# A change to a kernel

A Trainium2 kernel in raw Bass. Each change is traced through the code before it is run; then its result is given, and at the end why.

## The inputs

From the reference program:

~~~python
kernel_name = 'mk_xattn_ffn_d1_seqx_r4_9a0e3e'
~~~

The reference program's inputs, by name, type and shape:

~~~text
x: float32 [1, 2048, 256]
ctx_512: float32 [1, 1601, 128]
L0_xattn_Wq: float32 [256, 256]
L0_xattn_Wkv: float32 [512, 128]
L0_xattn_Wo: float32 [256, 256]
L0_ffn_kernel_router_DE: float32 [256, 8]
L0_ffn_kernel_gating_EDF: float32 [8, 256, 512]
L0_ffn_kernel_up_EDF: float32 [8, 256, 512]
L0_ffn_kernel_down_EFD: float32 [8, 512, 256]
~~~

## The kernel

This version passes the check below. Parts that the changes do not touch are left out, as marked.

~~~python
from contextlib import ExitStack
import struct
import concourse.bass as bass
from concourse import mybir
F32, F32R, BF16 = mybir.dt.float32, mybir.dt.float32r, mybir.dt.bfloat16
ALU = mybir.AluOpType
ACT = mybir.ActivationFunctionType
AX = mybir.AxisListType
P = 128
LN_EPS = 1e-5
CHUNK = 512
QT = CHUNK // P
QUAD = 32
HPG = P // QUAD
K_PARTS = (0, 1, 0, 2, 0, 1)
Q_PARTS = (0, 0, 1, 0, 2, 1)
BLOCKS = len(K_PARTS)
MAX_BANKS = (5, 6, 7)
JOB_BANKS = 5
O_BANK = 4
AHEAD = 28
NORM_SLOT = 30
SPLIT_AT = 7
RECIP_SLOT = 15
TURN_LAG = 5
def positive(value):
    return not isinstance(value, int) or value > 0
def slots_of(v, last):
    steady = not isinstance(v, int)
    has_next = steady or v + 1 < last
    has_after = steady or v + 2 < last
    before = steady or v > 0
    rest = [("max", 1, i) for i in range(AHEAD, 64)] if has_next else [None] * NORM_SLOT
    more = [("max", 2, i) for i in range(AHEAD)] if has_after else []
    spread = [("spread", -1, 0)] if before else []
    turn = [("turn", 1, 0)] if has_next else []
    return rest[:NORM_SLOT] + spread + rest[NORM_SLOT:] + more[:TURN_LAG] + turn + more[TURN_LAG:]
def build(nc, x, ctxT, WqT, WkvT, WoT, router, gating, up, down, out):
    T, D = x.shape
    L, KEYS = ctxT.shape
    E, _, F = gating.shape
    DT = D // P
    FT = F // P
    NTILES = T // P
    NCH = T // CHUNK
    HEADS = 16
    HD = D // HEADS
    G = HEADS // HPG
    UNITS = NCH * G
    KT = -(-KEYS // P)
    LASTK = KEYS - (KT - 1) * P
    KPAD = KEYS + KEYS % 2
    ROWS = BLOCKS * HD
    CROWS = ROWS + 3
    SCALE = float(HD) ** -0.5
    STEP = KEYS // 4
    SLOTS = 66
    MT_HEADS = P // HD
    assert KT % 2 == 1 and L == P and HPG * (HD + 1) <= P and CROWS <= P and UNITS % 4 == 0
    PRO_SLOTS = 64 + 1 + AHEAD
    with ExitStack() as stack:
        def at(name, shape, dt, offset):
            return nc.alloc_sbuf_tensor_at(name, shape, dt, offset=offset)
        def sem(name):
            return stack.enter_context(nc.semaphore(name))
        K_BYTES = G * HPG * KPAD * 2
        Q_BYTES = UNITS * HPG * CHUNK * 2
        V_BYTES = G * KT * P * 4
        VC_BYTES = KT * P * 4
        P_BYTES = 2 * HPG * CHUNK * 4
        O_BYTES = UNITS * CHUNK * 4
# ... lines 72 to 80 left out
        small = [s_at]
        def little(name, shape, dt):
            size = 4 if dt in (F32, F32R) else 2
            for n in shape[1:]:
                size *= n
            small[0] += -small[0] % 32
            t = at(name, shape, dt, small[0])
            small[0] += size
            assert small[0] <= end, name
            return t
        Kst = at("Kst", [P, G * HPG * KPAD], BF16, k_at)
        Qst = at("Qst", [P, UNITS * HPG * CHUNK], BF16, q_at)
        V = at("V", [P, G * KT * P], F32, v_at)
        Vcur = at("Vcur", [P, KT, P], F32, vc_at)
        probs = at("probs", [P, 2, HPG, CHUNK], F32, p_at)
        OT = at("OT", [P, UNITS * CHUNK], F32, o_at)
        xt = at("xt", [P, NCH, QT, D], F32, p_at)
        ctx_sb = at("ctx_sb", [P, KEYS], F32, vc_at)
        Kp = at("Kp", [P, DT, 3, KPAD], BF16, v_at)
# ... lines 100 to 104 left out
        WB = (2 * DT * F + FT * D) * 4
# ... lines 106 to 118 left out
        prod = at("prod", [P, 2, CHUNK], F32, o_at + 2 * FT * CHUNK * 4 + 2 * CHUNK * 4)
        assert wA + 2 * WB <= v_at and DT * T * 4 + 2 * QT * D * 4 <= V_BYTES
        assert 2 * WB + DT * T * 4 <= K_BYTES
        ident = little("ident", [P, P], F32)
# ... lines 123 to 141 left out
        rt2 = little("rt2", [P, DT, 2 * E], F32R)
        iota = little("iota", [P, NTILES, E], F32)
        rbase = o_at + 2 * FT * CHUNK * 4 + 4 * CHUNK * 4
        rn = [rbase]
        def routed(name, shape):
            n = 4
            for k in shape[1:]:
                n *= k
            t = at(name, shape, F32, rn[0])
            rn[0] += n + -n % 32
            assert rn[0] <= s_at
            return t
        W8 = [P, NTILES, E]
        W1 = [P, NTILES, 1]
# ... lines 156 to 165 left out
        ps = stack.enter_context(nc.psum_tensor("ps", [P, 8, CHUNK], F32))
        s_wkv, s_wq, s_ctx = sem("s_wkv"), sem("s_wq"), sem("s_ctx")
        s_x = [sem(f"s_x{j}") for j in range(NCH)]
        s_ident, s_pfill = sem("s_ident"), sem("s_pfill")
        s_stat, s_var, s_sd, s_xn = sem("s_stat"), sem("s_var"), sem("s_sd"), sem("s_xn")
        s_chain = sem("s_chain")
        s_job = sem("s_job")
        s_high, s_rest, s_mid, s_low = sem("s_high"), sem("s_rest"), sem("s_mid"), sem("s_low")
        s_xT, s_v, s_vzero, s_vone = sem("s_xT"), sem("s_v"), sem("s_vzero"), sem("s_vone")
        s_kout = [sem(f"s_kout{mt}") for mt in range(DT)]
        s_qout = [[sem(f"s_qout{j}_{mt}") for mt in range(DT)] for j in range(NCH)]
        s_kin = [sem(f"s_kin{n}") for n in range(3)]
        s_qin = [sem(f"s_qin{mt}") for mt in range(DT)]
        s_qmore = sem("s_qmore")
        s_score, s_prob, s_av, s_vcur = sem("s_score"), sem("s_prob"), sem("s_av"), sem("s_vcur")
# ... lines 181 to 183 left out
        s_osb, s_den, s_rden, s_rrow = sem("s_osb"), sem("s_den"), sem("s_rden"), sem("s_rrow")
        s_acc, s_wo, s_wozero, s_rt = sem("s_acc"), sem("s_wo"), sem("s_wozero"), sem("s_rt")
        s_proj, s_resid, s_n2, s_turn2 = sem("s_proj"), sem("s_resid"), sem("s_n2"), sem("s_turn2")
        s_h2, s_l2, s_rt2, s_logit, s_route = sem("s_h2"), sem("s_l2"), sem("s_rt2"), sem("s_logit"), sem("s_route")
        s_shift, s_exp, s_iota = sem("s_shift"), sem("s_exp"), sem("s_iota")
        s_wraw, s_whi, s_wlo = sem("s_wraw"), sem("s_whi"), sem("s_wlo")
        s_gate, s_up, s_silu, s_prod = sem("s_gate"), sem("s_up"), sem("s_silu"), sem("s_prod")
        s_fhi, s_flo, s_down, s_sum, s_out = sem("s_fhi"), sem("s_flo"), sem("s_down"), sem("s_sum"), sem("s_out")
        kparts = nc.dram_tensor("kparts", [DT, 3, P, KEYS], BF16, kind="Internal").ap()
        qparts = nc.dram_tensor("qparts", [NCH, DT, 3, P, CHUNK], BF16, kind="Internal").ap()
        block = stack.enter_context(nc.Block())
        def prologue_slots():
            ahead = [("max", 1, i) for i in range(AHEAD)]
            return [("max", 0, i) for i in range(64)] + ahead[:TURN_LAG] + [("turn", 0, 0)] + ahead[TURN_LAG:]
        KC = [(k, min(CHUNK, KEYS - k)) for k in range(0, KEYS, CHUNK)]
        def chunk_jobs(j):
            return [("T", j, dt) for dt in range(DT)] + [("Q", j, mt) for mt in range(DT)]
        def key_jobs(mt):
            return [("K", mt, kc) for kc in range(len(KC))]
        early = [("N", 0, 0)] + key_jobs(0) + chunk_jobs(0) + key_jobs(1) + [("N", 1, 0)] + chunk_jobs(1)
        late = []
        for j in range(2, NCH):
            early.append(("N", j, 0))
            late += chunk_jobs(j)
        late += [("V", kt, 0) for kt in range(KT)]
        opening = list(early)
        for n, what in enumerate(prologue_slots()):
            opening.append(what)
            if n % 3 == 2 and late:
                opening.append(late.pop(0))
        assert not late
        jobs = [job for job in opening if job[0] in "KTQV"]
        number = {job: n for n, job in enumerate(jobs)}
        splits = [job for job in jobs if job[0] in "KQ"]
        nth_split = {job: n for n, job in enumerate(splits)}
        turns = [job for job in jobs if job[0] == "T"]
        nth_turn = {job: n for n, job in enumerate(turns)}
        def part(job, p):
            kind, a, b = job
            if kind == "K":
                k0, n = KC[b]
                return Kp[:, a, p, k0:k0 + n]
            return Qp[:, b, p, a * CHUNK:(a + 1) * CHUNK]
        def width(job):
            return KC[job[2]][1] if job[0] == "K" else CHUNK
        def emptied(eng, job):
            if job[0] in "KQ":
                eng.wait_ge(s_rest, nth_split[job] + 1)
            elif job[0] == "T":
                eng.wait_ge(s_xT, nth_turn[job] + 1)
            else:
                eng.wait_ge(s_v, job[1] + 1)
        def keys_of(t):
            return P if t < KT - 1 else LASTK
        def group_of(v):
            return v % G
        def slot_base(v):
            if isinstance(v, int) and v == 0:
                return PRO_SLOTS
            if isinstance(v, int) and v == UNITS - 1:
                return PRO_SLOTS - 1 + (UNITS - 1) * SLOTS - AHEAD
            return v * SLOTS + (PRO_SLOTS - 1)
        def bank_of(v, i):
            first = PRO_SLOTS if isinstance(v, int) and v == 0 else (
                slot_base(v) if isinstance(v, int) else PRO_SLOTS - 1)
            return MAX_BANKS[(first + i) % 3]
        def normalised(eng, u):
            if isinstance(u, int) and u >= UNITS - 2:
                eng.wait_ge(s_free, slot_base(UNITS - 1) + 1 + (u - (UNITS - 2)))
            else:
                eng.wait_ge(s_free, slot_base(u + 1) + (NORM_SLOT + 1))
        def turned(u):
            if isinstance(u, int) and u == 0:
                return 64 + TURN_LAG + 1
            lag = 0 if isinstance(u, int) and u == UNITS - 1 else TURN_LAG
            return (u - 1) * SLOTS + (PRO_SLOTS - 1 + 64 - AHEAD + 1 + lag + 1)
        def each_unit(eng, body):
            body(0, 0)
            with eng.Fori(0, (UNITS - 4) // 2) as pair:
                body(pair * 2 + 1, 1)
                body(pair * 2 + 2, 0)
            for v in range(UNITS - 3, UNITS):
                body(v, v % 2)
        def piece(i):
            c, qt, q = i // 16, i // 4 % 4, i % 4
            return c, qt, q * STEP, STEP if q < 3 else KEYS - 3 * STEP
        def steps(eng, step):
            step(0, 1)
            with eng.Fori(0, E // 2 - 1) as i:
                for k in range(2, 10):
                    step(i, k)
            for k in range(2, 8):
                step(E // 2 - 1, k)
        TOTAL_SLOTS = slot_base(UNITS - 1) + 1
        LAST_BANK, ROUTE_BANK, TURN_BANKS = 7, O_BANK, (5, 6)
        @block.sync
        def _(sp):
            xv = x.rearrange("(j q p) d -> j p q d", j=NCH, p=P)
            sp.dma_start(xt[:, 0], xv[0]).then_inc(s_x[0], 16)
            sp.dma_start(wkv[:], WkvT).then_inc(s_wkv, 16)
            sp.dma_start(ctx_sb[:], ctxT).then_inc(s_ctx, 16)
            sp.dma_start(wq[:], WqT.rearrange("(t p) n -> p t n", p=P)).then_inc(s_wq, 16)
            for j in range(1, NCH):
                sp.dma_start(xt[:, j], xv[j]).then_inc(s_x[j], 16)
            sp.dma_start(rt[:], router.rearrange("(t p) e -> p t e", p=P)).then_inc(s_rt, 16)
            Kv = Kst[:].rearrange("p (h k) -> p h k", k=KPAD)
            Qv = Qst[:].rearrange("p (j h i) -> p j h i", j=NCH, i=CHUNK)
            def keys_out(mt):
                sp.wait_ge(s_low, nth_split[("K", mt, len(KC) - 1)] + 1)
                sp.dma_start(kparts[mt].rearrange("a p k -> p a k"), Kp[:, mt, :, 0:KEYS]).then_inc(s_kout[mt], 16)
            def keys_in(mt, h0, h1, done):
                sp.wait_ge(s_kout[mt], 16)
                for b in range(BLOCKS):
                    sp.dma_start(Kv[b * HD:(b + 1) * HD, mt * MT_HEADS + h0:mt * MT_HEADS + h1, 0:KEYS],
                                 kparts[mt, K_PARTS[b], h0 * HD:h1 * HD].rearrange(
                                     "(h d) k -> d h k", d=HD)).then_inc(done, 16)
            def queries_out(j, mt):
                sp.wait_ge(s_low, nth_split[("Q", j, mt)] + 1)
                sp.dma_start(qparts[j, mt].rearrange("a p i -> p a i"),
                             Qp[:, mt, :, j * CHUNK:(j + 1) * CHUNK]).then_inc(s_qout[j][mt], 16)
            def queries_in(j, mt, done):
                sp.wait_ge(s_qout[j][mt], 16)
                for b in range(BLOCKS):
                    sp.dma_start(Qv[b * HD:(b + 1) * HD, j, mt * MT_HEADS:(mt + 1) * MT_HEADS, :],
                                 qparts[j, mt, Q_PARTS[b]].rearrange("(h d) i -> d h i", d=HD)).then_inc(done, 16)
            keys_out(0)
            keys_in(0, 0, HPG, s_kin[0])
# ... lines 311 to 316 left out
            keys_in(1, 0, MT_HEADS, s_kin[2])
            for j in range(1, NCH):
                for mt in range(DT):
                    queries_out(j, mt)
                for mt in range(DT):
                    queries_in(j, mt, s_qmore)
            def send_crow(v):
                sp.wait_ge(s_cpart, v + 1)
                for p in range(3):
                    row = Qst[ROWS + p:ROWS + p + 1, bass.ds(v * (HPG * CHUNK), HPG * CHUNK)]
                    sp.dma_start(row.rearrange("o (t i) -> o t i", i=P), cpart[:, p, :]).then_inc(s_crow, 16)
            def spread_den(v):
                sp.wait_ge(s_osb, v + 1)
                sp.dma_start(den[:], osb[0:P:QUAD, :].rearrange("c (e i) -> c e i", e=QUAD // HPG)).then_inc(s_den, 16)
                sp.wait_ge(s_rden, v + 1)
                if positive(v):
                    normalised(sp, v - 1)
                sp.dma_start(rrow[:].rearrange("c (e i) -> c e i", e=QUAD // HPG), rden[:]).then_inc(s_rrow, 16)
            send_crow(0)
            def body(v, odd):
                if positive(v):
                    spread_den(v - 1)
                if isinstance(v, int) and v == UNITS - 2:
                    sp.wait_ge(s_score, (UNITS - 2) * KT * HPG)
                    sp.dma_start(acc[:], x.rearrange("(n p) d -> p n d", p=P)).then_inc(s_acc, 16)
# ... lines 342 to 345 left out
                    load_expert(0)
                if not isinstance(v, int) or v + 1 < UNITS:
                    send_crow(v + 1)
            def load_expert(e):
                if positive(e):
                    sp.wait_ge(s_wlo, e)
                sp.dma_start(wraw[:, 0].rearrange("p (t f) -> p t f", f=F),
                             gating.rearrange("e (t p) f -> p (e t) f", p=P)[:, bass.ds(e * DT, DT), :]).then_inc(s_wraw, 16)
                sp.dma_start(wraw[:, 1].rearrange("p (t f) -> p t f", f=F),
                             up.rearrange("e (t p) f -> p (e t) f", p=P)[:, bass.ds(e * DT, DT), :]).then_inc(s_wraw, 16)
                sp.dma_start(wraw[:, 2].rearrange("p (t n) -> p t n", n=D),
                             down.rearrange("e (t p) n -> p (e t) n", p=P)[:, bass.ds(e * FT, FT), :]).then_inc(s_wraw, 16)
            each_unit(sp, body)
            spread_den(UNITS - 1)
            with sp.Fori(1, E) as e:
                load_expert(e)
            for j in range(NCH):
                sp.wait_ge(s_sum, (E - 1) * NTILES + (j + 1) * QT)
                sp.dma_start(out.rearrange("(j q p) d -> j p q d", j=NCH, p=P)[j],
                             acc[:, j * QT:(j + 1) * QT, :]).then_inc(s_out, 16)
            sp.wait_ge(s_out, 16 * NCH)
        @block.gpsimd
        def _(pool):
            pool.memset(ident[:], 0.0).then_inc(s_pfill, 1)
            pool.wait_ge(s_pfill, 1)
            pool.affine_select(out=ident[:], in_=ident[:], compare_op=ALU.not_equal, fill=1.0, base=0,
                               pattern=[[-1, P]], channel_multiplier=1).then_inc(s_ident, 1)
            pool.memset(zeros[:], 0.0).then_inc(s_iota, 1)
            pool.memset(select[:], 1.0).then_inc(s_pfill, 1)
            pool.wait_ge(s_pfill, 2)
            pool.affine_select(out=select[:], in_=select[:], compare_op=ALU.is_ge, fill=0.0, base=0,
                               pattern=[[1, P]], channel_multiplier=-QUAD).then_inc(s_pfill, 1)
            pool.wait_ge(s_pfill, 3)
            pool.affine_select(out=select[:], in_=select[:], compare_op=ALU.is_ge, fill=0.0, base=QUAD - 1,
                               pattern=[[-1, P]], channel_multiplier=QUAD).then_inc(s_ident, 1)
            for k in range(E):
                pool.memset(iota[:, :, k:k + 1], float(k)).then_inc(s_iota, 1)
            two_ones = struct.unpack("<f", struct.pack("<I", 0x3F803F80))[0]
            pool.wait_ge(s_iota, 1 + E)
            pool.wait_ge(s_ident, 2)
            pool.memset(Kst[ROWS:CROWS, :].bitcast(F32), two_ones).then_inc(s_ident, 1)
            pool.wait_ge(s_ident, 3)
            def low(n):
                w = width(splits[n])
                pool.wait_ge(s_mid, n + 1)
                pool.tensor_tensor(part(splits[n], 2), rest[n % 2][:, 0:w], part(splits[n], 1),
                                   ALU.subtract).then_inc(s_low, 1)
            def clear_v(n, g0, g1):
                cols = V[:, g0 * KT * P:g1 * KT * P]
                pool.memset(cols, 0.0).then_inc(s_vzero, 1)
                pool.wait_ge(s_vzero, n)
                pool.memset(cols.rearrange("p (n w) -> p n w", w=QUAD)[:, :, 0:1], 1.0).then_inc(s_vone, 1)
            for n, job in enumerate(splits):
                low(n)
                if job == ("Q", 1, 1):
                    for mt in range(DT):
                        pool.wait_ge(s_kout[mt], 16)
                    clear_v(1, 0, 2)
            pool.wait_ge(s_job, number[("Q", NCH - 1, DT - 1)] + 1)
            clear_v(2, 2, G)
            def copy_v(v, kt):
                n = keys_of(kt)
                if positive(v):
                    pool.wait_ge(s_av, v * KT + (kt + 1 - KT))
                pool.wait_ge(s_v, KT)
                pool.tensor_copy(Vcur[0:n, kt, :],
                                 V[0:n, bass.ds(group_of(v) * (KT * P) + kt * P, P)]).then_inc(s_vcur, 1)
            def split_c(v):
                pool.wait_ge(s_iota, 1)
                pool.wait_ge(s_free, turned(v))
                if positive(v):
                    pool.wait_ge(s_crow, v * 48)
                pool.tensor_tensor(cpart[:, 0, :], negc[:], zeros[0:16, 0].to_broadcast([16, P]), ALU.add).then_inc(s_csplit, 1)
                pool.wait_ge(s_csplit, v * 4 + 1)
# ... lines 420 to 430 left out
            def split_expert(e, half):
                pool.wait_ge(s_wraw, e * 48 + 48)
                if not isinstance(e, int):
                    pool.wait_ge(s_down, e * NTILES - NTILES)
                elif e == 1:
                    pool.wait_ge(s_score, UNITS * KT * HPG)
                pool.tensor_tensor(w_hi[half][:], wraw[:], zeros[:].to_broadcast([P, 3, FT * D]),
                                   ALU.add).then_inc(s_whi, 1)
                pool.wait_ge(s_whi, e + 1)
                pool.tensor_tensor(w_lo[half][:], wraw[:], w_hi[half][:].bitcast(F32),
                                   ALU.subtract).then_inc(s_wlo, 1)
            def body(v, odd):
                if isinstance(v, int) and v == UNITS - 2:
                    pool.wait_ge(s_score, (UNITS - 2) * KT * HPG)
                    pool.memset(wo[:], 0.0).then_inc(s_wozero, 1)
                if isinstance(v, int) and v == UNITS - 1:
                    return
                for kt in range(KT):
                    if kt == SPLIT_AT:
                        split_c(v + 1)
                    copy_v(v + 1, kt)
# ... lines 452 to 458 left out
        def _(act):
            def deviation(j):
                act.wait_ge(s_var, j + 1)
                act.activation(sd[:], ve[:], ACT.Sqrt).then_inc(s_sd, 1)
            def high(job):
                n = nth_split[job]
                act.wait_ge(s_job, number[job] + 1)
                act.copy(part(job, 0), ps[:, number[job] % JOB_BANKS, 0:width(job)]).then_inc(s_high, 1)
            def turned(job):
                _, j, dt = job
                act.wait_ge(s_job, number[job] + 1)
                if j >= 2:
                    act.wait_ge(s_job, number[("Q", j - 2, DT - 1)] + 1)
                act.copy(xnT[j % 2][:, dt, :], ps[:, number[job] % JOB_BANKS, :]).then_inc(s_xT, 1)
            def values(kt):
                n = keys_of(kt)
                job = number[("V", kt, 0)]
                act.wait_ge(s_job, job + 1)
                act.copy(V[0:n, :].rearrange("p (g k c w) -> p k g c w", g=G, k=KT, c=HPG)[:, kt, :, :, 1:1 + HD],
                         ps[0:n, job % JOB_BANKS, 0:D].rearrange("p (g c d) -> p g c d", g=G, c=HPG)).then_inc(s_v, 1)
            def middle(n):
                w = width(splits[n])
                act.wait_ge(s_rest, n + 1)
                act.copy(part(splits[n], 1), rest[n % 2][:, 0:w]).then_inc(s_mid, 1)
            for job in opening:
                if job[0] == "N":
                    deviation(job[1])
                elif job[0] == "T":
                    turned(job)
                elif job[0] == "V":
                    if job[1] == 0:
                        act.wait_ge(s_vone, 2)
                    values(job[1])
                elif job[0] in "KQ":
                    high(job)
                    if nth_split[job] and splits[nth_split[job] - 1] != ("Q", 0, 1):
                        middle(nth_split[job] - 1)
                    if job == ("Q", 0, 1) or job == splits[-1]:
                        middle(nth_split[job])
            def exp(v, t, c, odd):
                n = keys_of(t)
                act.wait_ge(s_score, v * (KT * HPG) + (t * HPG + c + 1))
                if c == 0:
                    used = v * KT + (t - 1)
                    if positive(used):
                        act.wait_ge(s_av, used)
                act.activation(probs[0:n, (t + odd) % 2, c, :], ps[0:n, c, :], ACT.Exp, scale=SCALE).then_inc(s_prob, 1)
            def take_output(v):
                act.wait_ge(s_av, v * KT + KT)
                if positive(v):
                    normalised(act, v - 1)
                act.copy(osb[:], ps[:, O_BANK, :]).then_inc(s_osb, 1)
            def body(v, odd):
                for t in range(KT):
                    for c in range(HPG):
                        exp(v, t, c, odd)
                    if t == 0 and positive(v):
                        take_output(v - 1)
            each_unit(act, body)
            take_output(UNITS - 1)
            def high2(j):
                for dt in range(DT):
                    act.wait_ge(s_turn2, j * DT + dt + 1)
                    act.copy(x2_hi[:, dt, j * CHUNK:(j + 1) * CHUNK], ps[:, TURN_BANKS[dt], :]).then_inc(s_h2, 1)
            for j in range(NCH):
                deviation(NCH + j)
                if j:
                    high2(j - 1)
            high2(NCH - 1)
            def hidden(i, k):
                n = i * 8 + k
                for f in range(FT):
                    idx = n * FT + f
                    act.wait_ge(s_gate, idx + 1)
                    if positive(idx - 1):
                        act.wait_ge(s_prod, idx - 1)
                    act.activation(silu[:, f % 2, :], ps[:, 2 * (f % 2), :], ACT.Silu).then_inc(s_silu, 1)
                    act.wait_ge(s_prod, idx + 1)
                    if positive(n - 1):
                        act.wait_ge(s_down, n * QT - QT)
                    act.copy(f_hi[k % 2][:, f, :], prod[:, f % 2, :]).then_inc(s_fhi, 1)
            hidden(0, 0)
            act.wait_ge(s_shift, 1)
            act.activation(prob[:], work[:], ACT.Exp).then_inc(s_exp, 1)
            act.wait_ge(s_shift, 2)
            act.activation(total[:], pick[:], ACT.Exp).then_inc(s_exp, 1)
            steps(act, hidden)
        @block.vector
        def _(dve):
            links = [0]
            def link(instruction):
                links[0] += 1
                instruction.then_inc(s_chain, 1)
                dve.wait_ge(s_chain, links[0])
            def norm_rows(k, src, dst):
                for q in range(QT):
                    dve.bn_stats(stats[:, q, :], src(q)).then_inc(s_stat, 1)
                dve.wait_ge(s_stat, k * 2 * QT + QT)
# ... lines 557 to 566 left out
                for q in range(QT):
                    last = dve.tensor_scalar(dst(q), src(q), mv[:, q, 0:1], rs[:, q:q + 1],
                                             ALU.subtract, ALU.mult)
                    if q < QT - 1:
                        last.then_inc(s_chain, 1)
                        links[0] += 1
                return last
            def norm1(j):
                dve.wait_ge(s_x[j], 16)
                norm_rows(j, lambda q: xt[:, j, q, :], lambda q: xt[:, j, q, :]).then_inc(s_xn, 1)
            def split(job):
                n, w = nth_split[job], width(job)
                dve.wait_ge(s_high, n + 1)
                if n >= 2:
                    dve.wait_ge(s_low, n - 1)
                dve.tensor_tensor(rest[n % 2][:, 0:w], ps[:, number[job] % JOB_BANKS, 0:w], part(job, 0),
                                  ALU.subtract).then_inc(s_rest, 1)
            def slot(v, count, bank, what, u):
                kind, _, i = what
                dve.wait_ge(s_slot, count)
                if kind == "max":
                    n = piece(i)[3]
                    dve.tensor_reduce(mx[:, i:i + 1], ps[:, bank, 0:n], AX.X, ALU.max).then_inc(s_free, 1)
                elif kind == "turn":
                    if positive(u):
                        dve.wait_ge(s_cpart, u)
                    dve.tensor_scalar(negc[:], ps[0:16, bank, 0:P], -1.0, None, ALU.mult).then_inc(s_free, 1)
                else:
                    dve.tensor_tensor(OT[:, bass.ds(u * CHUNK, CHUNK)], osb[:], ps[:, bank, :],
                                      ALU.mult).then_inc(s_free, 1)
            def row_max(u, count):
                dve.wait_ge(s_free, count)
                dve.tensor_reduce(cmax[:], mx[:].rearrange("p (a b) -> p a b", b=4), AX.X,
                                  ALU.max).then_inc(s_cmax, 1)
                dve.wait_ge(s_cmax, u + 1)
            def invert(u):
                dve.wait_ge(s_den, u * 16 + 16)
                if positive(u):
                    dve.wait_ge(s_rrow, u * 16)
                dve.reciprocal(rden[:], den[:]).then_inc(s_rden, 1)
            n = 0
            waiting = []
            for step_no, what in enumerate(opening):
                while waiting and (waiting[0][0] <= step_no or what[0] == "N" and n == 0):
                    split(waiting.pop(0)[1])
                if what[0] == "N":
# ... lines 613 to 618 left out
                elif what[0] in "KQ":
                    waiting.append((step_no + (3 if n else 0), what))
                elif what[0] in ("max", "turn"):
                    slot(0, n + 1, MAX_BANKS[n % 3], what, what[1])
# ... lines 623 to 625 left out
            def body(v, odd):
                first = slot_base(v)
                n = 0
                for i, what in enumerate(slots_of(v, UNITS)):
                    if i == RECIP_SLOT and positive(v):
                        invert(v - 1)
                    if what is None:
                        continue
                    slot(v, first + (n + 1), bank_of(v, n), what, v + what[1])
                    n += 1
                    if what == ("max", 1, 63):
                        row_max(v + 1, first + n)
            each_unit(dve, body)
            def residual(j):
                for q in range(QT):
                    n = j * QT + q
                    dve.wait_ge(s_proj, n + 1)
                    dve.tensor_tensor(acc[:, n, :], ps[:, n % 4, 0:D], acc[:, n, :], ALU.add).then_inc(s_resid, 1)
                dve.wait_ge(s_resid, (j + 1) * QT)
                if j >= 2:
                    dve.wait_ge(s_turn2, (j - 1) * DT)
                norm_rows(NCH + j, lambda q: acc[:, j * QT + q, :], lambda q: xn2[:, j % 2, q, :]).then_inc(s_n2, 1)
            def low2(j):
                for dt in range(DT):
                    cols = slice(j * CHUNK, (j + 1) * CHUNK)
                    dve.wait_ge(s_h2, j * DT + dt + 1)
                    dve.tensor_tensor(x2_lo[:, dt, cols], ps[:, TURN_BANKS[dt], :],
                                      x2_hi[:, dt, cols].bitcast(F32), ALU.subtract).then_inc(s_l2, 1)
            dve.wait_ge(s_acc, 16)
            residual(0)
            invert(UNITS - 1)
            residual(1)
            low2(0)
            dve.wait_ge(s_slot, TOTAL_SLOTS + 1)
            dve.tensor_tensor(OT[:, (UNITS - 1) * CHUNK:UNITS * CHUNK], osb[:], ps[:, LAST_BANK, :],
                              ALU.mult).then_inc(s_free, 1)
            residual(2)
            low2(1)
            residual(3)
            low2(2)
            low2(3)
            def product(i, k):
                n = i * 8 + k
                for f in range(FT):
                    idx = n * FT + f
                    dve.wait_ge(s_up, idx + 1)
                    dve.wait_ge(s_silu, idx + 1)
                    if positive(idx - 1):
                        dve.wait_ge(s_fhi, idx - 1)
                    dve.tensor_tensor(prod[:, f % 2, :], silu[:, f % 2, :], ps[:, 2 * (f % 2) + 1, :],
                                      ALU.mult).then_inc(s_prod, 1)
                    dve.wait_ge(s_fhi, idx + 1)
                    dve.tensor_tensor(f_lo[k % 2][:, f, :], prod[:, f % 2, :], f_hi[k % 2][:, f, :].bitcast(F32),
                                      ALU.subtract).then_inc(s_flo, 1)
            def add_up(i, k):
                n = i * 8 + k
                e = i * 2 + k // 4
                for q in range(QT):
                    tile = k % 4 * QT + q
                    dve.wait_ge(s_down, n * QT + (q + 1))
                    dve.scalar_tensor_tensor(acc[:, tile, :], ps[:, 4 + q, 0:D],
                                             weight[:, bass.ds(e * NTILES + tile, 1)], acc[:, tile, :],
                                             op0=ALU.mult, op1=ALU.add).then_inc(s_sum, 1)
            def step(i, k):
                product(i, k)
                add_up(i, k - 1)
            def route():
                wide = lambda a: a[:].to_broadcast(W8)
                lv = ps[:, ROUTE_BANK, 0:NTILES * 2 * E].rearrange("p (n w) -> p n w", w=2 * E)
                dve.wait_ge(s_logit, 1)
                link(dve.tensor_copy(logit[:], lv[:, :, 0:E]))
                link(dve.tensor_tensor(logit[:], logit[:], lv[:, :, E:2 * E], ALU.add))
                link(dve.tensor_reduce(top1[:], logit[:], AX.X, ALU.max))
                dve.tensor_tensor(work[:], logit[:], wide(top1), ALU.subtract).then_inc(s_shift, 1)
                dve.wait_ge(s_exp, 1)
                link(dve.tensor_reduce(total[:], prob[:], AX.X, ALU.add))
                link(dve.reciprocal(pick[:], total[:]))
                link(dve.tensor_tensor(prob[:], prob[:], wide(pick), ALU.mult))
                def first_largest(top, hot):
                    link(dve.tensor_reduce(top[:], prob[:], AX.X, ALU.max))
                    link(dve.tensor_tensor(hot[:], prob[:], wide(top), ALU.is_equal))
                    link(dve.scalar_tensor_tensor(work[:], hot[:], -float(E), iota[:], op0=ALU.mult, op1=ALU.add))
                    link(dve.tensor_reduce(pick[:], work[:], AX.X, ALU.min))
                    link(dve.tensor_tensor(hot[:], work[:], wide(pick), ALU.is_equal))
                dve.wait_ge(s_iota, 1 + E)
                first_largest(top1, hot1)
                link(dve.scalar_tensor_tensor(prob[:], hot1[:], -2.0, prob[:], op0=ALU.mult, op1=ALU.add))
                first_largest(top2, hot2)
                dve.tensor_tensor(pick[:], top2[:], top1[:], ALU.subtract).then_inc(s_shift, 1)
                dve.wait_ge(s_exp, 2)
                link(dve.tensor_scalar(top1[:], total[:], 1.0, None, ALU.add))
                link(dve.reciprocal(top1[:], top1[:]))
                link(dve.tensor_tensor(top2[:], total[:], top1[:], ALU.mult))
                link(dve.tensor_tensor(hot1[:], hot1[:], wide(top1), ALU.mult))
                link(dve.tensor_tensor(hot2[:], hot2[:], wide(top2), ALU.mult))
                dve.tensor_tensor(weight[:].rearrange("p (e n) -> p n e", n=NTILES), hot1[:], hot2[:],
                                  ALU.add).then_inc(s_route, 1)
                dve.wait_ge(s_route, 1)
            product(0, 0)
            route()
            steps(dve, step)
            add_up(E // 2 - 1, 7)
        @block.tensor
        def _(pe):
            pe.wait_ge(s_wkv, 16)
            pe.wait_ge(s_ctx, 16)
            def fill(job):
                n, (kind, a, b) = number[job], job
                bank = ps[:, n % JOB_BANKS, :]
                if n >= JOB_BANKS:
                    emptied(pe, jobs[n - JOB_BANKS])
                if kind == "K":
                    k0, w = KC[b]
                    pe.matmul(bank[:, 0:w], wkv[:, a * P:(a + 1) * P], ctx_sb[:, k0:k0 + w],
                              start=True, stop=True).then_inc(s_job, 1)
                elif kind == "T":
                    pe.wait_ge(s_ident, 1)
                    pe.wait_ge(s_xn, a + 1)
                    for q in range(QT):
                        mm = pe.transpose(bank[:, q * P:(q + 1) * P], xt[:, a, q, b * P:(b + 1) * P], ident[:])
                    mm.then_inc(s_job, 1)
                elif kind == "Q":
                    pe.wait_ge(s_wq, 16)
                    pe.wait_ge(s_xT, (a + 1) * DT)
                    for dt in range(DT):
                        mm = pe.matmul(bank, wq[:, dt, b * P:(b + 1) * P], xnT[a % 2][:, dt, :],
                                       start=(dt == 0), stop=(dt == DT - 1))
                    mm.then_inc(s_job, 1)
                else:
# ... lines 755 to 757 left out
            def slot(v, before, bank, what, u):
                kind, _, i = what
                if positive(before - 2):
                    pe.wait_ge(s_free, before - 2)
                if kind == "max":
                    c, qt, k0, n = piece(i)
                    g = group_of(u)
                    pe.matmul(ps[:, bank, 0:n],
                              Qst[0:ROWS, bass.ds(u * (HPG * CHUNK) + (c * CHUNK + qt * P), P)],
                              Kst[0:ROWS, bass.ds(g * (HPG * KPAD) + (c * KPAD + k0), n)],
                              start=True, stop=True).then_inc(s_slot, 1)
                elif kind == "turn":
                    pe.wait_ge(s_cmax, u + 1)
                    pe.transpose(ps[0:16, bank, 0:P], cmax[:], ident[:]).then_inc(s_slot, 1)
                else:
                    pe.wait_ge(s_rrow, u * 16 + 16)
                    pe.matmul(ps[:, bank, :], select[:], rrow[:], start=True, stop=True).then_inc(s_slot, 1)
            def stacked(g):
                pe.wait_ge(s_kin[min(g, 2)], BLOCKS * 16)
                pe.wait_ge(s_qin[g // 2], BLOCKS * 16)
            n = 0
            for what in opening:
                if what[0] in ("max", "turn"):
                    if n == 0:
                        pe.wait_ge(s_ident, 3)
                        stacked(0)
                    if what == ("max", 1, 0):
                        stacked(1)
                    slot(0, n, MAX_BANKS[n % 3], what, what[1])
                    n += 1
                elif what[0] != "N":
                    fill(what)
            for job in jobs[-JOB_BANKS:]:
                emptied(pe, job)
            def score(v, t, c):
                n = keys_of(t)
                g = group_of(v)
                done = v * (KT * HPG) + (t * HPG + c + 1 - HPG)
                if positive(done):
                    pe.wait_ge(s_prob, done)
                pe.matmul(ps[0:n, c, :],
                          Kst[0:CROWS, bass.ds(g * (HPG * KPAD) + (c * KPAD + t * P), n)],
                          Qst[0:CROWS, bass.ds(v * (HPG * CHUNK) + c * CHUNK, CHUNK)],
                          start=True, stop=True).then_inc(s_score, 1)
            def attend(v, t, odd):
                n = keys_of(t)
                pe.wait_ge(s_prob, v * (KT * HPG) + (t * HPG + HPG))
                pe.wait_ge(s_vcur, v * KT + (t + 1))
                if t == 0 and positive(v):
                    pe.wait_ge(s_osb, v)
                for c in range(HPG):
                    mm = pe.matmul(ps[c * QUAD:(c + 1) * QUAD, O_BANK, :], Vcur[0:n, t, c * QUAD:(c + 1) * QUAD],
                                   probs[0:n, (t + odd) % 2, c, :], start=(t == 0), stop=(t == KT - 1))
                mm.then_inc(s_av, 1)
            def body(v, odd):
                first = slot_base(v)
                todo = list(enumerate(slots_of(v, UNITS)))
                n = [0]
                def next_slot():
                    if not todo:
                        return
                    _, what = todo.pop(0)
                    if what is None:
                        return
                    if isinstance(v, int) and v == 0 and what == ("max", 2, 0):
                        stacked(2)
                    slot(v, first + n[0], bank_of(v, n[0]), what, v + what[1])
                    n[0] += 1
                pe.wait_ge(s_crow, v * 48 + 48)
                for t in range(KT):
                    for c in range(HPG):
                        score(v, t, c)
                        next_slot()
                    if t:
                        attend(v, t - 1, odd)
                    elif positive(v):
                        attend(v - 1, KT - 1, 1 - odd)
                    next_slot()
                while todo:
                    next_slot()
                if isinstance(v, int) and v == 0:
                    pe.wait_ge(s_qmore, (NCH - 1) * DT * BLOCKS * 16)
            each_unit(pe, body)
            attend(UNITS - 1, KT - 1, (UNITS - 1) % 2)
            def project(j):
                normalised(pe, (j + 1) * G - 1)
                for q in range(QT):
                    n = j * QT + q
                    if n >= 4:
                        pe.wait_ge(s_resid, n - 3)
                    for g in range(G):
                        mm = pe.matmul(ps[:, n % 4, 0:D], OT[:, (j * G + g) * CHUNK + q * P:(j * G + g) * CHUNK + (q + 1) * P],
                                       wo[:, g, :], start=(g == 0), stop=(g == G - 1))
                    mm.then_inc(s_proj, 1)
            def turn2(j):
                pe.wait_ge(s_n2, j + 1)
                if j:
                    pe.wait_ge(s_l2, j * DT)
                for dt in range(DT):
                    for q in range(QT):
                        mm = pe.transpose(ps[:, TURN_BANKS[dt], q * P:(q + 1) * P],
                                          xn2[:, j % 2, q, dt * P:(dt + 1) * P], ident[:])
                    mm.then_inc(s_turn2, 1)
            pe.wait_ge(s_wo, HPG * 16)
            pe.wait_ge(s_free, TOTAL_SLOTS)
            project(0)
            project(1)
            turn2(0)
            pe.wait_ge(s_rrow, UNITS * 16)
            pe.matmul(ps[:, LAST_BANK, :], select[:], rrow[:], start=True, stop=True).then_inc(s_slot, 1)
            project(2)
            turn2(1)
            project(3)
            turn2(2)
            turn2(3)
            def gate_up(i, k):
                n = i * 8 + k
                j, half = k % 4, k // 4 % 2
                cols = slice(j * CHUNK, (j + 1) * CHUNK)
                pe.wait_ge(s_l2, (j + 1) * DT)
                if j == 0:
                    pe.wait_ge(s_wlo, i * 2 + (k // 4 + 1))
                for f in range(FT):
                    idx = n * FT + f
                    for m, (filled, used) in enumerate(((s_gate, s_silu), (s_up, s_prod))):
                        if positive(idx - 1):
                            pe.wait_ge(used, idx - 1)
                        pairs = [(w, r, dt) for dt in range(DT) for w, r in
                                 ((w_hi, x2_hi), (w_hi, x2_lo), (w_lo, x2_hi))]
                        for a, (w, r, dt) in enumerate(pairs):
                            mm = pe.matmul(ps[:, 2 * (f % 2) + m, :],
                                           w[half][:, m, dt * F + f * P:dt * F + (f + 1) * P], r[:, dt, cols],
                                           start=(a == 0), stop=(a == len(pairs) - 1))
                        mm.then_inc(filled, 1)
            def down_rows(i, k):
                n = i * 8 + k
                half = k // 4 % 2
                pe.wait_ge(s_flo, n * FT + FT)
                for q in range(QT):
                    if positive(n):
                        pe.wait_ge(s_sum, n * QT + (q + 1 - QT))
                    pairs = [(a, w, f) for f in range(FT) for a, w in
                             ((f_hi, w_hi), (f_hi, w_lo), (f_lo, w_hi))]
                    for b, (a, w, f) in enumerate(pairs):
                        mm = pe.matmul(ps[:, 4 + q, 0:D], a[k % 2][:, f, q * P:(q + 1) * P],
                                       w[half][:, 2, f * D:(f + 1) * D], start=(b == 0), stop=(b == len(pairs) - 1))
                    mm.then_inc(s_down, 1)
            pe.wait_ge(s_resid, NTILES)
            gate_up(0, 0)
            pe.wait_ge(s_rt2, 1)
            pe.wait_ge(s_l2, NCH * DT)
            for n in range(NTILES):
                pairs = [(r, dt) for r in (x2_hi, x2_lo) for dt in range(DT)]
                for a, (r, dt) in enumerate(pairs):
                    mm = pe.matmul(ps[:, ROUTE_BANK, n * 2 * E:(n + 1) * 2 * E], r[:, dt, n * P:(n + 1) * P],
                                   rt2[:, dt, :], start=(a == 0), stop=(a == len(pairs) - 1))
            mm.then_inc(s_logit, 1)
            def step(i, k):
                gate_up(i, k)
                if isinstance(i, int) and i == 0 and k == 1:
                    pe.wait_ge(s_route, 1)
                down_rows(i, k - 1)
            steps(pe, step)
            down_rows(E // 2 - 1, 7)
def kernel(x, ctx_512, L0_xattn_Wq, L0_xattn_Wkv, L0_xattn_Wo, L0_ffn_kernel_router_DE,
           L0_ffn_kernel_gating_EDF, L0_ffn_kernel_up_EDF, L0_ffn_kernel_down_EFD):
    import numpy as np
    import concourse.bacc as bacc
# ... lines 926 to 939 left out
    for name, a in laid.items():
        a = np.ascontiguousarray(a)
        arrays[f"in_{name}"] = a
        args[name] = nc.dram_tensor(f"in_{name}", a.shape, mybir.dt.from_np(a.dtype), kind="ExternalInput").ap()
    shape = laid["x"].shape
    args["out"] = nc.dram_tensor("out_x", shape, F32, kind="ExternalOutput").ap()
    build(nc, **args)
    r = run_bass_kernel_spmd(nc, [arrays], core_ids=[0])
    return r.results[0]["out_x"].reshape((1,) + shape)
~~~

## The check

Each version is built for the chip and then run in the instruction-level simulator with its race detector on. The run must end, and the outputs must be finite and agree with the reference within bounds. A version can fail by a data race, a semaphore race, a deadlock, NaN or inf, wrong values, a read of memory that it has not written, or a refusal by the build. The simulator fills memory that was never written with NaN and refuses most reads of bytes that still belong to an earlier tile.

## Change 1, to the kernel above

~~~diff
--- before.py
+++ after.py
@@ -196,15 +196,17 @@
             ahead = [("max", 1, i) for i in range(AHEAD)]
             return [("max", 0, i) for i in range(64)] + ahead[:TURN_LAG] + [("turn", 0, 0)] + ahead[TURN_LAG:]
         KC = [(k, min(CHUNK, KEYS - k)) for k in range(0, KEYS, CHUNK)]
-        def chunk_jobs(j):
-            return [("T", j, dt) for dt in range(DT)] + [("Q", j, mt) for mt in range(DT)]
+        def turn_jobs(j):
+            return [("T", j, dt) for dt in range(DT)]
+        def query_jobs(j):
+            return [("Q", j, mt) for mt in range(DT)]
         def key_jobs(mt):
             return [("K", mt, kc) for kc in range(len(KC))]
-        early = [("N", 0, 0)] + key_jobs(0) + chunk_jobs(0) + key_jobs(1) + [("N", 1, 0)] + chunk_jobs(1)
+        early = ([("N", 0, 0)] + key_jobs(0) + turn_jobs(0) + [("N", 1, 0)] + query_jobs(0) + [("N", 2, 0)]
+                 + key_jobs(1) + [("N", 3, 0)] + turn_jobs(1) + query_jobs(1))
         late = []
         for j in range(2, NCH):
-            early.append(("N", j, 0))
-            late += chunk_jobs(j)
+            late += turn_jobs(j) + query_jobs(j)
         late += [("V", kt, 0) for kt in range(KT)]
         opening = list(early)
         for n, what in enumerate(prologue_slots()):
@@ -378,13 +380,6 @@
             pool.wait_ge(s_pfill, 3)
             pool.affine_select(out=select[:], in_=select[:], compare_op=ALU.is_ge, fill=0.0, base=QUAD - 1,
                                pattern=[[-1, P]], channel_multiplier=QUAD).then_inc(s_ident, 1)
-            for k in range(E):
-                pool.memset(iota[:, :, k:k + 1], float(k)).then_inc(s_iota, 1)
-            two_ones = struct.unpack("<f", struct.pack("<I", 0x3F803F80))[0]
-            pool.wait_ge(s_iota, 1 + E)
-            pool.wait_ge(s_ident, 2)
-            pool.memset(Kst[ROWS:CROWS, :].bitcast(F32), two_ones).then_inc(s_ident, 1)
-            pool.wait_ge(s_ident, 3)
             def low(n):
                 w = width(splits[n])
                 pool.wait_ge(s_mid, n + 1)
@@ -401,6 +396,13 @@
                     for mt in range(DT):
                         pool.wait_ge(s_kout[mt], 16)
                     clear_v(1, 0, 2)
+            for k in range(E):
+                pool.memset(iota[:, :, k:k + 1], float(k)).then_inc(s_iota, 1)
+            two_ones = struct.unpack("<f", struct.pack("<I", 0x3F803F80))[0]
+            pool.wait_ge(s_iota, 1 + E)
+            pool.wait_ge(s_ident, 2)
+            pool.memset(Kst[ROWS:CROWS, :].bitcast(F32), two_ones).then_inc(s_ident, 1)
+            pool.wait_ge(s_ident, 3)
             pool.wait_ge(s_job, number[("Q", NCH - 1, DT - 1)] + 1)
             clear_v(2, 2, G)
             def copy_v(v, kt):
@@ -524,7 +526,6 @@
                 deviation(NCH + j)
                 if j:
                     high2(j - 1)
-            high2(NCH - 1)
             def hidden(i, k):
                 n = i * 8 + k
                 for f in range(FT):
@@ -538,6 +539,7 @@
                         act.wait_ge(s_down, n * QT - QT)
                     act.copy(f_hi[k % 2][:, f, :], prod[:, f % 2, :]).then_inc(s_fhi, 1)
             hidden(0, 0)
+            high2(NCH - 1)
             act.wait_ge(s_shift, 1)
             act.activation(prob[:], work[:], ACT.Exp).then_inc(s_exp, 1)
             act.wait_ge(s_shift, 2)
@@ -663,7 +665,6 @@
             low2(1)
             residual(3)
             low2(2)
-            low2(3)
             def product(i, k):
                 n = i * 8 + k
                 for f in range(FT):
@@ -722,6 +723,7 @@
                                   ALU.add).then_inc(s_route, 1)
                 dve.wait_ge(s_route, 1)
             product(0, 0)
+            low2(NCH - 1)
             route()
             steps(dve, step)
             add_up(E // 2 - 1, 7)
@@ -869,7 +871,6 @@
             turn2(1)
             project(3)
             turn2(2)
-            turn2(3)
             def gate_up(i, k):
                 n = i * 8 + k
                 j, half = k % 4, k // 4 % 2
@@ -904,9 +905,10 @@
                     mm.then_inc(s_down, 1)
             pe.wait_ge(s_resid, NTILES)
             gate_up(0, 0)
+            turn2(NCH - 1)
             pe.wait_ge(s_rt2, 1)
-            pe.wait_ge(s_l2, NCH * DT)
             for n in range(NTILES):
+                pe.wait_ge(s_l2, (n // QT + 1) * DT)
                 pairs = [(r, dt) for r in (x2_hi, x2_lo) for dt in range(DT)]
                 for a, (r, dt) in enumerate(pairs):
                     mm = pe.matmul(ps[:, ROUTE_BANK, n * 2 * E:(n + 1) * 2 * E], r[:, dt, n * P:(n + 1) * P],
~~~

### Trace

1. The diff, hunk by hunk.
 - Opening: `chunk_jobs` becomes `turn_jobs` and `query_jobs`. N1, N2 and N3 move among the K, T and Q jobs. This touches the order of DVE norms and ACT deviations, over `xt`, `sd`, `s_xn` and `s_sd`.
 - Pool, removal: the `iota` memsets (`s_iota`), the `Kst[ROWS:CROWS]` memset, and the waits `s_iota >= 1 + E`, `s_ident >= 2` and `s_ident >= 3` leave the place before `low`.
 - Pool, insertion: the same lines stand after the `splits` loop, before the wait for the last Q job.
 - ACT: `high2(NCH - 1)` moves behind `hidden(0, 0)`.
 - DVE: `low2(3)` moves behind `product(0, 0)` as `low2(NCH - 1)`.
 - PE: `turn2(3)` moves behind `gate_up(0, 0)` (banks 5 and 6). The routing wait on `s_l2` becomes one per tile (bank 4).

2. Job order. The literal calls `residual(3)` and `project(3)` give NCH = 4, and `TURN_BANKS[dt]` with two entries fits DT = 2.
 Before, the early part was N0, K0, T0, Q0, K1, N1, T1, Q1, N2, N3. After, it is N0, K0, T0, N1, Q0, N2, K1, N3, T1, Q1.
 With the N entries removed, both lists read K0, T0, Q0, K1, T1, Q1. So `jobs`, `number`, `splits` and `nth_turn` keep their values, and with them the bank `number % 5` of each job. The late list is still T2, Q2, T3, Q3, V.

3. Can an earlier N block DVE against ACT? At an N with n == 0, DVE flushes its waiting splits.
 Before N1 the last K0 split needs `s_high` for that job. ACT issues that copy before its `deviation(1)`, which keeps the list order.
 The split also needs `s_low >= n - 1`, that is `low(n-2)`, which needs `middle(n-2)`. ACT runs that after `high` of job n-1, ahead of `high` of job n.
 At N2 the Q(0,1) split is flushed before `norm1(2)`. ACT's `middle` of Q(0,1) waits only for that split and precedes `deviation(2)`. The next job, K1's first, skips a second middle through `splits[nth_split[job] - 1] != ("Q", 0, 1)`.
 At N3 the last K1 split needs the K1 highs, all earlier on ACT. T1 on PE waits `s_xn >= 2`, set by norm 1. The norms run in the order 0, 1, 2, 3 as before. Lines 613 to 618 and part of `norm_rows` are left out, so only the printed dependencies are settled here. They show no cycle.

4. The Pool removal: which waits went with the lines? `pool.wait_ge(s_iota, 1 + E)` also covered the `zeros` memset, and `low` does not read `zeros`: its operands are `rest` and `part(..., 1)`, the first written by DVE and the second by ACT, behind `s_mid`.
 `split_c` reads `zeros` after `pool.wait_ge(s_iota, 1)`. DVE's `route` still waits `s_iota >= 1 + E`. So no read of those buffers comes loose from its writer.

5. Who consumes `s_ident` = 3? The printed increments are three: `ident` select (1), `select` select (2), `Kst` memset (3).
 PE consumes it in the opening loop: `if n == 0: pe.wait_ge(s_ident, 3)`, ahead of the first slot, `("max", 0, 0)`. Question: can Pool reach the third increment while PE stands there?

6. Pool after the change runs `for n, job in enumerate(splits): low(n)` to the end, and only then the `iota` memsets and the `Kst` memset. The inserted lines sit at the loop's own indentation, so they follow its last trip and are not inside the `("Q", 1, 1)` branch.
 `splits` holds every K and Q job of `opening`, the late ones included.
 The late ones are placed by `opening.append(what); if n % 3 == 2 and late: opening.append(late.pop(0))`. So T(2,0) follows slot 2, T(2,1) slot 5, Q(2,0) slot 8, Q(2,1) slot 11, T(3,0) slot 14, T(3,1) slot 17, Q(3,0) slot 20 and Q(3,1) slot 23. All four late Q jobs stand behind slot 0 on PE.

7. The early trips by hand. With c K jobs per `mt`, splits 0 to 2c+3 cover K0, Q0, K1 and Q1. Pool's `low` for these needs only work that PE fills before slot 0. At ("Q", 1, 1) Pool waits for `s_kout[0]` and `s_kout[1]`, which need `s_low` of K jobs already done, and runs `clear_v(1, 0, 2)`. The SP lines 311 to 316 are left out, and they cannot help what follows.
 Next trip, n = 2c+4, is Q(2,0). `low` waits `s_mid >= 2c+5`. ACT's `middle(2c+4)` waits `s_rest >= 2c+5`. DVE's split waits `s_high`, ACT's `high` waits `s_job` for Q(2,0), and PE issues that matmul after slot 8.

8. PE at slot 0 has `s_ident` = 2 and needs 3. Pool at `low(2c+4)` needs Q(2,0), which stands behind slot 0 on PE. Could anything else raise `s_ident`? The only printed increments are Pool's three, and the third is behind the loop. Could PE pass slot 0 by reordering? The wait is an entry in its instruction stream, and the later fills stand behind it; the Trainium skill's TensorE page limits its reordering to LDWEIGHTS pulled ahead of matmuls, with matmuls in program order. No timing of DMA or engines breaks the circle.
 In the old order the `Kst` memset came before the first `low`, needing only Pool's own two selects and memsets, so PE passed slot 0. The cycle is new.

9. The tail, briefly. PE's `turn2(3)` waits `s_n2 >= 4` and `s_l2 >= 6`. DVE does `low2(2)` before `product(0, 0)`, so both are met. ACT's `hidden(0, 0)` needs `s_prod` from `product(0, 0)`, which precedes `low2(3)` on DVE, while `high2(3)` follows `hidden(0, 0)` on ACT. The three orders agree.
 Banks 5 and 6 are not used by `gate_up`, which takes 0 to 3. `down_rows` into 4 to 7 comes after `s_route >= 1`, itself behind `low2(3)`. The routing tile n = 12 waits `s_l2 >= 8`, and tiles 0 to 11 wait 2, 4 and 6. Nothing here closes a circle, and none of it is reached.

10. Weighing. The N moves and the tail moves hold on the printed lines. The moved `Kst` memset is certain to fail on every schedule: PE waits for it at slot 0, Pool waits for Q(2,0), and Q(2,0) waits for PE. It comes in the prologue, before any of the tail code. The forecast is a deadlock, with PE stopped at `s_ident` = 2 and Pool at `s_mid`.

Verdict before the run: it deadlocks (chance of passing: 2 in 100).

### Result

The version deadlocked.

~~~text
DeadlockException: Deadlock detected!
simulate(): machine quiescent with 17 timeline(s) still parked — deadlock:
  core 0 I-1114: parked on SemWait { wait: SyncWait { sync_type: semaphore, id: 114, ant_name: Some("s_job"), wait_mode: sem_ge_imm, wait_value: Some(17), wait_reg: None }, receive_overhead_ns: 4 }
  core 0 I-169: parked on SemWait { wait: SyncWait { sync_type: semaphore, id: 118, ant_name: Some("s_low"), wait_mode: sem_ge_imm, wait_value: Some(12), wait_reg: None }, receive_overhead_ns: 0 }
  core 0 I-2867: parked on SemWait { wait: SyncWait { sync_type: semaphore, id: 143, ant_name: Some("s_slot"), wait_mode: sem_ge_imm, wait_value: Some(1), wait_reg: None }, receive_overhead_ns: 7 }
  core 0 I-417: parked on SemWait { wait: SyncWait { sync_type: semaphore, id: 117, ant_name: Some("s_mid"), wait_mode: sem_ge_imm, wait_value: Some(12), wait_reg: None }, receive_overhead_ns: 35 }
[cut]
~~~

## Trying a fix

Step 8 found the circle; step 7 places Pool one trip late. In the cut message, Pool waits `s_mid` >= 12 at `low(11)`, Q(1,1): its `middle` follows `high` of Q(2,0) on ACT, parked at `s_job` >= 17 for T(2,0). The `Kst` memset must precede that `low`.

~~~diff
--- before.py
+++ after.py
@@ -392,4 +392,12 @@
                 pool.memset(cols.rearrange("p (n w) -> p n w", w=QUAD)[:, :, 0:1], 1.0).then_inc(s_vone, 1)
             for n, job in enumerate(splits):
+                if job == ("Q", 1, 1):
+                    for k in range(E):
+                        pool.memset(iota[:, :, k:k + 1], float(k)).then_inc(s_iota, 1)
+                    two_ones = struct.unpack("<f", struct.pack("<I", 0x3F803F80))[0]
+                    pool.wait_ge(s_iota, 1 + E)
+                    pool.wait_ge(s_ident, 2)
+                    pool.memset(Kst[ROWS:CROWS, :].bitcast(F32), two_ones).then_inc(s_ident, 1)
+                    pool.wait_ge(s_ident, 3)
                 low(n)
                 if job == ("Q", 1, 1):
@@ -397,11 +405,4 @@
                         pool.wait_ge(s_kout[mt], 16)
                     clear_v(1, 0, 2)
-            for k in range(E):
-                pool.memset(iota[:, :, k:k + 1], float(k)).then_inc(s_iota, 1)
-            two_ones = struct.unpack("<f", struct.pack("<I", 0x3F803F80))[0]
-            pool.wait_ge(s_iota, 1 + E)
-            pool.wait_ge(s_ident, 2)
-            pool.memset(Kst[ROWS:CROWS, :].bitcast(F32), two_ones).then_inc(s_ident, 1)
-            pool.wait_ge(s_ident, 3)
             pool.wait_ge(s_job, number[("Q", NCH - 1, DT - 1)] + 1)
             clear_v(2, 2, G)
~~~

The lows up to Q(1,0) need only work before slot 0: `middle(10)` follows `high` of Q(1,1). Pool then raises `s_ident` to 3 before it waits on `middle(11)`, so PE passes slot 0 and reaches T(2,0) and Q(2,0). The counts stay the same. The remaining risk is the moved tail, never reached so far, where a left-out address might overlap `xn2`, which `turn2(3)` now reads later. A pass is likely. Chance of passing: 83 in 100.

The patched version passed the check.

The run confirms that the early place of the `Kst` memset lets the check end, and that the tail passes with it; the patched version was not run on a chip. The patch cures the fault. It gives up the memsets' place behind the whole loop: `low(11)` and later trips now follow them. "must precede that `low`" holds only while PE's wait stays at slot 0. That wait could instead stand before the scores, since only `score` reads `Kst[0:CROWS]`.

## Why change 1 failed

An increment that one engine waits for must not stand behind work fed by instructions queued after that wait. The rule comes from the code: each engine takes its own waits in order, and ACT defers each `middle` but a few to the next split. Before the change the memset stood ahead of the first `low` and needed only Pool's own work. A chip would hang too, as the cycle is in the program's own semaphores.

The trace in hindsight. Steps 5, 6 and 8 decided it: the circle from PE's wait at slot 0 through Pool's `low` loop back to PE is real. One link is wrong.

Step 7, "needs only work that PE fills before slot 0", is false for Q(1,1), whose `middle` ACT defers. So Pool never gets to the `s_kout` waits or `clear_v(1, 0, 2)` there.

Step 8, "Pool at `low(2c+4)`", is false: with c = 4 that would be `low(12)`, one trip later than the message shows.

The tail judged sound in step 9 also stands in the patched version, which passed.

To carry over. When an increment is moved behind a loop on one engine, follow every trip's producers, deferred copies such as `middle(n - 1)` included, and check that none is queued behind the wait for that increment.
